# Attention phase: double-buffering the per-segment row maxima between the score-row reductions and the per-block maximum

A Trainium2 kernel in raw Bass, reviewed for correctness before it was run.

## The reference

~~~python
import numpy as np
import jax
import jax.numpy as jnp
def _softmax(x, axis=-1):
    return jax.nn.softmax(x, axis=axis)
def _gelu(x):
    return jax.nn.gelu(x, approximate=True)
def _silu(x):
    return jax.nn.silu(x)
def _sigmoid(x):
    return jax.nn.sigmoid(x)
def _layernorm(x, axis=-1, eps=1e-05):
    m = jnp.mean(x, axis=axis, keepdims=True)
    v = jnp.var(x, axis=axis, keepdims=True)
    return (x - m) / jnp.sqrt(v + eps)
def _scatter_add(tgt, idx, src, axis=0):
    return tgt.at[idx].add(src)
def _segment_sum(src, seg, n):
    return jax.ops.segment_sum(src, seg, n)
kernel_name = 'mk_seq_postln_d1_jaxref_r4_2034ee'
def setup_inputs(seed: int=0):
    np.random.seed(seed)
    _w = jnp.asarray
    def _L0_attn_setup():
        import jax, jax.numpy as jnp
        import numpy as np
        import math
        N_HEAD = 16
        N_EMBD = 256
        HEAD_D = N_EMBD // N_HEAD
        BASE = 2500
        def rope(Y):
            d = Y.shape[-1]
            t = Y.shape[-2]
            theta = BASE ** (-2.0 * jnp.arange(d // 2, dtype=Y.dtype) / d)
            theta2 = jnp.concatenate([theta, theta], axis=0)
            pos = jnp.arange(1, t + 1, dtype=Y.dtype)
            C = pos[:, None] * theta2[None, :]
            cos, sin = (jnp.cos(C), jnp.sin(C))
            Y2 = jnp.concatenate([-Y[..., d // 2:], Y[..., :d // 2]], axis=-1)
            return Y * cos + Y2 * sin
        key = jax.random.key(seed)
        ks = jax.random.split(key, 9)
        s = 0.02
        x = jax.random.normal(ks[0], (4, 512, N_EMBD), dtype=jnp.float32)
        Wq = jax.random.normal(ks[1], (N_EMBD, N_EMBD), dtype=jnp.float32) * s
        bq = jnp.zeros((N_EMBD,), dtype=jnp.float32)
        Wk = jax.random.normal(ks[2], (N_EMBD, N_EMBD), dtype=jnp.float32) * s
        bk = jnp.zeros((N_EMBD,), dtype=jnp.float32)
        Wv = jax.random.normal(ks[3], (N_EMBD, N_EMBD), dtype=jnp.float32) * s
        bv = jnp.zeros((N_EMBD,), dtype=jnp.float32)
        Wo = jax.random.normal(ks[4], (N_EMBD, N_EMBD), dtype=jnp.float32) * s
        bo = jnp.zeros((N_EMBD,), dtype=jnp.float32)
        return {'x': x, 'Wq': Wq, 'bq': bq, 'Wk': Wk, 'bk': bk, 'Wv': Wv, 'bv': bv, 'Wo': Wo, 'bo': bo}
    _L0_attn_in = _L0_attn_setup()
    def _L0_ffn_setup():
        import jax, jax.numpy as jnp
        import numpy as np
        D_IN, D_HID = (256, 1024)
        def _ternary(key, shape):
            return jax.random.randint(key, shape, -1, 2).astype(jnp.float32)
        def _tlin(x, w, s):
            return jnp.einsum('bsi,oi->bso', x, w) * s
        key = jax.random.key(seed)
        ks = jax.random.split(key, 12)
        inv = lambda fan: 1.0 / np.sqrt(fan).astype(np.float32)
        return {'x': jax.random.normal(ks[0], (4, 512, D_IN), dtype=jnp.float32), 'w1_w': _ternary(ks[1], (D_HID, D_IN)), 'w1_s': jax.random.uniform(ks[2], (D_HID,), dtype=jnp.float32) * inv(D_IN), 'w2_w': _ternary(ks[3], (D_HID, D_IN)), 'w2_s': jax.random.uniform(ks[4], (D_HID,), dtype=jnp.float32) * inv(D_IN), 'h1_w': _ternary(ks[5], (D_HID, D_HID)), 'h1_s': jax.random.uniform(ks[6], (D_HID,), dtype=jnp.float32) * inv(D_HID), 'h2_w': _ternary(ks[7], (D_HID, D_HID)), 'h2_s': jax.random.uniform(ks[8], (D_HID,), dtype=jnp.float32) * inv(D_HID), 'w3_w': _ternary(ks[9], (D_IN, D_HID)), 'w3_s': jax.random.uniform(ks[10], (D_IN,), dtype=jnp.float32) * inv(D_HID)}
    _L0_ffn_in = _L0_ffn_setup()
    _d = {'L0_attn_x': _L0_attn_in['x'], 'L0_attn_Wq': _L0_attn_in['Wq'], 'L0_attn_bq': _L0_attn_in['bq'], 'L0_attn_Wk': _L0_attn_in['Wk'], 'L0_attn_bk': _L0_attn_in['bk'], 'L0_attn_Wv': _L0_attn_in['Wv'], 'L0_attn_bv': _L0_attn_in['bv'], 'L0_attn_Wo': _L0_attn_in['Wo'], 'L0_attn_bo': _L0_attn_in['bo'], 'L0_ffn_w1_w': _L0_ffn_in['w1_w'], 'L0_ffn_w1_s': _L0_ffn_in['w1_s'], 'L0_ffn_w2_w': _L0_ffn_in['w2_w'], 'L0_ffn_w2_s': _L0_ffn_in['w2_s'], 'L0_ffn_h1_w': _L0_ffn_in['h1_w'], 'L0_ffn_h1_s': _L0_ffn_in['h1_s'], 'L0_ffn_h2_w': _L0_ffn_in['h2_w'], 'L0_ffn_h2_s': _L0_ffn_in['h2_s'], 'L0_ffn_w3_w': _L0_ffn_in['w3_w'], 'L0_ffn_w3_s': _L0_ffn_in['w3_s']}
    _x0 = _d['L0_attn_x']
    _d['L0_attn_x'] = jax.random.normal(jax.random.fold_in(jax.random.key(seed), 1), (1, 4096, 256), dtype=_x0.dtype)
    del _x0
    return _d
def reference(L0_attn_x, L0_attn_Wq, L0_attn_bq, L0_attn_Wk, L0_attn_bk, L0_attn_Wv, L0_attn_bv, L0_attn_Wo, L0_attn_bo, L0_ffn_w1_w, L0_ffn_w1_s, L0_ffn_w2_w, L0_ffn_w2_s, L0_ffn_h1_w, L0_ffn_h1_s, L0_ffn_h2_w, L0_ffn_h2_s, L0_ffn_w3_w, L0_ffn_w3_s):
    def _L0_attn_ref(x, Wq, bq, Wk, bk, Wv, bv, Wo, bo):
        import jax, jax.numpy as jnp
        import numpy as np
        import math
        N_HEAD = 16
        N_EMBD = 256
        HEAD_D = N_EMBD // N_HEAD
        BASE = 2500
        def rope(Y):
            d = Y.shape[-1]
            t = Y.shape[-2]
            theta = BASE ** (-2.0 * jnp.arange(d // 2, dtype=Y.dtype) / d)
            theta2 = jnp.concatenate([theta, theta], axis=0)
            pos = jnp.arange(1, t + 1, dtype=Y.dtype)
            C = pos[:, None] * theta2[None, :]
            cos, sin = (jnp.cos(C), jnp.sin(C))
            Y2 = jnp.concatenate([-Y[..., d // 2:], Y[..., :d // 2]], axis=-1)
            return Y * cos + Y2 * sin
        b, t, _ = x.shape
        def split_heads(y):
            return y.reshape(b, t, N_HEAD, HEAD_D).transpose(0, 2, 1, 3)
        q = split_heads(x @ Wq.T + bq)
        k = split_heads(x @ Wk.T + bk)
        v = split_heads(x @ Wv.T + bv)
        q, k = (rope(q), rope(k))
        scale = math.sqrt(HEAD_D)
        att = jnp.einsum('bhqd,bhkd->bhqk', q, k) / scale
        mask = jnp.tril(jnp.ones((t, t), dtype=bool))
        att = jnp.where(mask, att, -jnp.inf)
        att = jax.nn.softmax(att, axis=-1)
        y = jnp.einsum('bhqk,bhkd->bhqd', att, v)
        y = y.transpose(0, 2, 1, 3).reshape(b, t, N_EMBD)
        return y @ Wo.T + bo
    def _L0_ffn_ref(x, w1_w, w1_s, w2_w, w2_s, h1_w, h1_s, h2_w, h2_s, w3_w, w3_s):
        import jax, jax.numpy as jnp
        import numpy as np
        D_IN, D_HID = (256, 1024)
        def _ternary(key, shape):
            return jax.random.randint(key, shape, -1, 2).astype(jnp.float32)
        def _tlin(x, w, s):
            return jnp.einsum('bsi,oi->bso', x, w) * s
        h = jax.nn.silu(_tlin(x, w1_w, w1_s)) * _tlin(x, w2_w, w2_s)
        h = jax.nn.gelu(_tlin(h, h1_w, h1_s), approximate=False)
        h = jax.nn.gelu(_tlin(h, h2_w, h2_s), approximate=False)
        return _tlin(h, w3_w, w3_s)
    x = L0_attn_x
    x = _layernorm(x + _L0_attn_ref(x, L0_attn_Wq, L0_attn_bq, L0_attn_Wk, L0_attn_bk, L0_attn_Wv, L0_attn_bv, L0_attn_Wo, L0_attn_bo), axis=-1)
    x = _layernorm(x + _L0_ffn_ref(x, L0_ffn_w1_w, L0_ffn_w1_s, L0_ffn_w2_w, L0_ffn_w2_s, L0_ffn_h1_w, L0_ffn_h1_s, L0_ffn_h2_w, L0_ffn_h2_s, L0_ffn_w3_w, L0_ffn_w3_s), axis=-1)
    return x
_drawn_inputs = setup_inputs
def setup_inputs(seed=0):
    import zlib
    import numpy as np
    out = dict(_drawn_inputs(seed))
    spreads = {'L0_attn_bq': (0.0, 0.8),
     'L0_attn_bk': (0.0, 0.8),
     'L0_attn_bv': (0.0, 0.1),
     'L0_attn_bo': (0.0, 0.1)}
    factors = {'L0_attn_Wq': 8.0,
     'L0_attn_Wk': 8.0,
     'L0_attn_Wv': 8.0,
     'L0_ffn_w1_w': 8.0,
     'L0_ffn_w1_s': 8.0,
     'L0_ffn_w2_w': 8.0,
     'L0_ffn_w2_s': 8.0,
     'L0_ffn_h1_w': 8.0,
     'L0_ffn_h1_s': 8.0,
     'L0_ffn_h2_w': 8.0,
     'L0_ffn_h2_s': 8.0,
     'L0_ffn_w3_w': 8.0,
     'L0_ffn_w3_s': 8.0}
    for name, (base, spread) in spreads.items():
        noise = np.random.default_rng([zlib.crc32(name.encode()), seed]).standard_normal(out[name].shape)
        drawn = base * np.exp(spread * noise) if base else spread * noise
        out[name] = jnp.asarray(drawn.astype(out[name].dtype))
    for name, factor in factors.items():
        out[name] = (out[name] * factor).astype(out[name].dtype)
    return out
~~~

## The kernel before

This version failed with a data race:

~~~text
RaceCondition: Single-core race (core 0)
WRITE(at_segmax) without proper synchronization with prior op READ(at_segmax) which is DVE instruction #211, but this WRITE is only synchronized with DVE instructions through #210.
Prior Instruction I-13203 : DVE TensorReduce wait:S[at_rows_taken]>=8 out=[dt.float32@at_negmax_set:[[32, 128], [1, 16]]] in=[dt.float32@at_segmax_set:[[128, 128], [8, 16], [1, 1]]] op=AluOpType.max axis=AxisListType.X negate=True  update:S[at_negmax_ready]++1
Current Instruction I-13205 : DVE TensorReduce wait:S[at_rows_ready]>=9 out=[dt.float32@at_segmax_set:[[128, 128], [64, 2]]] in=[dt.float32@at_row0_set:[[1024, 128], [512, 2], [1, 512]]] op=AluOpType.max axis=AxisListType.X  update:S[at_rows_taken]++1
~~~

Parts that the change does not touch are left out, as marked.

~~~python
import concourse.bass as bass
from concourse import mybir
from contextlib import ExitStack
import numpy as np
F32 = mybir.dt.float32
F32R = mybir.dt.float32r
BF16 = mybir.dt.bfloat16
ACT = mybir.ActivationFunctionType
ALU = mybir.AluOpType
AX = mybir.AxisListType
P = 128
T = 4096
D = 256
DH = D // P
HEADS = 16
HD = D // HEADS
CH = 512
NCH = T // CH
TPC = CH // P
NT = T // P
QUAD = 4
NQUAD = HEADS // QUAD
F = 1024
FK = F // P
VW = HD + 1
VROW = HEADS * VW + (32 - VW)
PARTS = 2
TERMS = [(0, 0), (0, 1), (1, 0)]
RING_R = 2
RING_K = 3
RING_P = 4
VALUE_LAG = 2
SROWS = HD * len(TERMS)
MASKED = -1e30
EPS = 1e-5
def project(nc, io, qp_d, kp_d, ones_d, v_d):
    with ExitStack() as ctx:
        def sb(name, shape, dt=F32):
            return ctx.enter_context(nc.sbuf_tensor("pr_" + name, shape, dt))
        def sem(name):
            return ctx.enter_context(nc.semaphore("pr_" + name))
# ... lines 42 to 58 left out
        main_ps = [ctx.enter_context(nc.psum_tensor(f"pr_main{i}", [P, CH], F32)) for i in range(2)]
        rot_ps = [ctx.enter_context(nc.psum_tensor(f"pr_rot{i}", [P, CH], F32)) for i in range(2)]
        v_ps = [ctx.enter_context(nc.psum_tensor(f"pr_v{i}", [P, 2, D], F32)) for i in range(2)]
# ... lines 62 to 76 left out
        PAIRS = 2 * DH
# ... lines 78 to 124 left out
            dve.sem_inc(pair_taken, 2)
            dve.sem_inc(v_taken, 2)
            dve.wait_ge(weights_loaded, 6 * 16)
            nc.vector.tensor_scalar(wq[:, :, :], wq[:, :, :], HD ** -0.5, None, ALU.mult).then_inc(weights_ready, 1)
            nc.vector.tensor_scalar(bias[:, 0:2 * DH], bias[:, 0:2 * DH], HD ** -0.5, None,
                                    ALU.mult).then_inc(weights_ready, 1)
            dve.wait_ge(weights_ready, 2)
            for w, wr in ((wq, wqr), (wk, wkr)):
                src = w[:, :, :].rearrange("p c (h e d) -> p (c h) e d", e=2, d=HD // 2)
                dst = wr[:, :, :].rearrange("p c (h e d) -> p (c h) e d", e=2, d=HD // 2)
                nc.vector.tensor_scalar(dst[:, :, 0, :], src[:, :, 1, :], -1.0, None, ALU.mult).then_inc(weights_ready, 1)
                nc.vector.tensor_copy(dst[:, :, 1, :], src[:, :, 0, :]).then_inc(weights_ready, 1)
            for i in range(2):
                b = bias[:, (2 * i + 1) * DH:(2 * i + 2) * DH]
                nc.vector.tensor_scalar(b, b, sign[:, 0:1], None, ALU.mult).then_inc(step, 1)
            dve.wait_ge(step, 2)
            dve.wait_ge(v_ones, 1)
            with dve.Fori(0, NCH // 2) as it:
                for u in range(2):
                    dve.wait_ge(tables_loaded[u], it * 32 + 32)
                    for i in range(2):
                        for half in range(DH):
                            m = PAIRS * u + DH * i + half
                            s = half
                            b0 = 2 * DH * i + half
                            steps = it * (2 * 2 * PAIRS) + 2 * m + 2
                            dve.wait_ge(pair_ready, it * 2 * PAIRS + m + 1)
                            nc.vector.scalar_tensor_tensor(out=t1[:, :], in0=main_ps[s][:, :], scalar=bias[:, b0:b0 + 1],
                                                           in1=cos[:, u, :], op0=ALU.add, op1=ALU.mult)
                            nc.vector.scalar_tensor_tensor(out=t2[:, :], in0=rot_ps[s][:, :],
                                                           scalar=bias[:, b0 + DH:b0 + DH + 1], in1=sin[:, u, :],
                                                           op0=ALU.add, op1=ALU.mult).then_inc(pair_taken, 1)
                            dve.wait_ge(pair_taken, it * 2 * PAIRS + m + 1 + 2)
                            nc.vector.tensor_tensor(full[:, :], t1[:, :], t2[:, :], ALU.add).then_inc(step, 1)
                            dve.wait_ge(step, steps + 1)
                            dve.wait_ge(parts_stored[s], it * 128 + 32 * (2 * u + i) + 32)
                            nc.vector.tensor_copy(parts[:, s, 0, :], full[:, :]).then_inc(step, 1)
                            dve.wait_ge(step, steps + 2)
                            nc.vector.tensor_tensor(parts[:, s, 1, :], full[:, :], parts[:, s, 0, :].bitcast(F32),
                                                    ALU.subtract).then_inc(parts_ready, 1)
                        dve.wait_ge(v_ready, it * 4 + 2 * u + i + 1)
                        dve.wait_ge(v_stored[i], it * 64 + 32 * u + 32)
                        for j in range(2):
                            last = nc.vector.tensor_tensor(
                                vals[:, i, j, :, 0:HD], v_ps[i][:, j, :].rearrange("p (h d) -> p h d", d=HD),
                                bv[:, :].rearrange("p (h d) -> p h d", d=HD), ALU.add)
                        last.then_inc(v_taken, 1)
        @block.sync
        def _(sp):
            for s in range(2):
                sp.sem_inc(parts_stored[s], 32)
                sp.sem_inc(v_stored[s], 32)
            sp.wait_ge(ones_ready, 1)
            sp.dma_start(ones_d.rearrange("a p (x t) -> (a p x) t", t=P), ones[:, :]).then_inc(ones_stored, 16)
            with sp.Fori(0, NCH // 2) as it:
                for u in range(2):
                    for i, dst in enumerate((qp_d, kp_d)):
                        for half in range(DH):
                            m = PAIRS * u + DH * i + half
                            sp.wait_ge(parts_ready, it * 2 * PAIRS + m + 1)
                            for a in range(PARTS):
                                sp.dma_start(dst[a, half * P:(half + 1) * P, bass.ts(it * 2 + u, CH)],
                                             parts[:, half, a, :].bitcast(F32)).then_inc(parts_stored[half], 16)
                        sp.wait_ge(v_taken, it * 4 + 2 * u + i + 1 + 2)
                        for j in range(2):
                            sp.dma_start(v_d[:, :, it * 2 + u, 2 * i + j, :].rearrange("q p e -> p q e"),
                                         vals[:, i, j, :, :].rearrange("p (q h) e -> p q (h e)", q=NQUAD)
                                         ).then_inc(v_stored[i], 16)
            for s in range(2):
                sp.wait_ge(parts_stored[s], 32 * (PAIRS * NCH // 2 + 1))
                sp.wait_ge(v_stored[s], 32 * (NCH + 1))
            sp.wait_ge(ones_stored, 16)
def attend_plan():
    blocks = []
    for quad in range(NQUAD):
        blocks += [(quad, c) for c in (range(NCH) if quad % 2 == 0 else reversed(range(NCH)))]
    rows = [(n, i, p, s) for n, (_, c) in enumerate(blocks) for i in range(TPC) for p in range(2) for s in range(c + 1)]
    groups = [(n, j) for n, (_, c) in enumerate(blocks) for j in range(TPC * (c + 1))]
    return blocks, rows, groups
def row_width(c, i, s):
    return CH if s < c else (i + 1) * P
def interleave(blocks, rows, groups):
    last_row = {n: r for r, (n, _, _, _) in enumerate(rows)}
    before = []
    pe = dve = act = 0.0
    row_end, key_end, max_ready = [], [], {}
    r = k = 0
    while k < QUAD * len(groups):
        n, j = groups[k // QUAD]
        key_at = key_end[k - RING_K] if k >= RING_K else 0.0
        row_at = row_end[r - RING_R] if r >= RING_R else 0.0
        if r <= last_row[n] or (r < len(rows) and row_at <= max(pe, key_at, max_ready[n]) and row_at <= max(key_at, max_ready[n])):
            m, i, p, s = rows[r]
            w = row_width(blocks[m][1], i, s)
            pe = max(pe, row_at) + 0.6 * w + 30.0
            dve = max(dve, pe + 200.0) + 2 * w * 1.04 + 60.0
            row_end.append(dve)
            if r == last_row[m]:
                max_ready[m] = dve + 9000.0
            r += 1
            continue
        before.append(r)
        w = min(CH, CH - (j * P - blocks[n][1] * CH))
        pe = max(pe, key_at, max_ready[n]) + 0.45 * w + 30.0
        act = max(act, pe + 200.0) + w * 0.833 + 90.0
        key_end.append(act)
        if k % QUAD == QUAD - 1:
            pe += 950.0
        k += 1
    return before
def attend(nc, io, qp_d, kp_d, ones_d, v_d, max_d, o_d):
    blocks, rows, groups = attend_plan()
    before = interleave(blocks, rows, groups)
    NB = len(blocks)
    NG = len(groups)
    NR = len(rows)
    last_row = {n: r for r, (n, _, _, _) in enumerate(rows)}
    last_group = {n: g for g, (n, _) in enumerate(groups)}
    diagonal = [g for g, (n, j) in enumerate(groups) if j >= TPC * blocks[n][1]]
    diagonals_to = {g: d + 1 for d, g in enumerate(diagonal)}
    out_after = {min(g + VALUE_LAG, NG - 1): n for n, g in last_group.items()}
    with ExitStack() as ctx:
        def sb(name, shape, dt=F32):
            return ctx.enter_context(nc.sbuf_tensor("at_" + name, shape, dt))
        def sem(name):
            return ctx.enter_context(nc.semaphore("at_" + name))
        qst = [sb(f"q_stack{u}", [P, 2, T], F32R) for u in range(2)]
        kst = [sb(f"k_stack{u}", [P, 2, T], F32R) for u in range(2)]
        vq = [sb(f"values{u}", [P, NT * QUAD * VW + 32 - VW]) for u in range(2)]
        probs = sb("probs", [P, RING_P, QUAD, CH])
        outs = sb("outs", [P, 2, CH])
        ident32 = sb("ident32", [P, P])
        mask32 = sb("mask32", [P, P])
        ident = sb("ident", [P, P], BF16)
        mask = sb("mask", [P, P], BF16)
        segmax = sb("segmax", [P, 2 * 2 * TPC, NCH])
        negmax = sb("negmax", [P, 2, 2 * 2 * TPC])
        negparts = sb("negparts", [P, 2, 2, 2, 2 * TPC], F32R)
        negrows = sb("negrows", [P, 2, 32])
        row_ps = [ctx.enter_context(nc.psum_tensor(f"at_row{i}", [P, 2, CH], F32)) for i in range(RING_R)]
        key_ps = [ctx.enter_context(nc.psum_tensor(f"at_key{i}", [P, CH], F32)) for i in range(RING_K)]
        o_ps = ctx.enter_context(nc.psum_tensor("at_o", [P, CH], F32))
        consts_loaded = sem("consts_loaded")
        consts_ready = sem("consts_ready")
        pad_ready = sem("pad_ready")
        first_loaded = [sem(f"first_loaded{c}") for c in range(NCH)]
        stacks_loaded = [sem(f"stacks_loaded{q}") for q in range(NQUAD)]
        ones_loaded = [sem(f"ones_loaded{u}") for u in range(2)]
        values_loaded = [sem(f"values_loaded{q}") for q in range(NQUAD)]
        rows_ready = sem("rows_ready")
        rows_taken = sem("rows_taken")
        negmax_ready = sem("negmax_ready")
        high_ready = sem("high_ready")
        negparts_ready = sem("negparts_ready")
        negrows_ready = sem("negrows_ready")
        max_spilled = sem("max_spilled")
        max_stored = [sem(f"max_stored{i}") for i in range(4)]
        keys_ready = sem("keys_ready")
        probs_ready = sem("probs_ready")
        masked = sem("masked")
        probs_used = sem("probs_used")
        out_taken = sem("out_taken")
        out_stored = [sem(f"out_stored{i}") for i in range(2)]
        block = ctx.enter_context(nc.Block())
        @block.gpsimd
        def _(pool):
            def split(n):
                half = n % 2
                pool.wait_ge(negmax_ready, n + 1)
                if n >= 2:
                    pool.wait_ge(negrows_ready, n - 1)
                source = negmax[:, half, :].rearrange("p (b x) -> p b x", b=2)
                nc.gpsimd.tensor_copy(negparts[:, half, :, 0, :], source).then_inc(high_ready, 1)
                pool.wait_ge(high_ready, n + 1)
                nc.gpsimd.tensor_tensor(negparts[:, half, :, 1, :], source, negparts[:, half, :, 0, :].bitcast(F32),
                                        ALU.subtract).then_inc(negparts_ready, 1)
            def cut(g):
                n, j = groups[g]
                q0 = j * P - blocks[n][1] * CH
                pool.wait_ge(probs_ready, QUAD * (g + 1))
                tile = probs[:, g % RING_P, :, q0:q0 + P]
                nc.gpsimd.affine_select(tile, tile, pattern=[[0, QUAD], [1, P]], compare_op=ALU.is_ge, fill=0.0,
                                        base=0, channel_multiplier=-1).then_inc(masked, 1)
            for u in range(2):
                nc.gpsimd.memset(vq[u][:, NT * QUAD * VW:], 0.0).then_inc(pad_ready, 1)
            done = 0
            for g in range(NG):
                for h in range(QUAD):
                    for r in range(done, before[QUAD * g + h]):
                        if r == last_row[rows[r][0]]:
                            split(rows[r][0])
                    done = before[QUAD * g + h]
                if g in diagonals_to:
                    cut(g)
        @block.sync
        def _(sp):
            def load_stacks(u, quad, t0, t1, loaded):
                q_v = qp_d.rearrange("a (q p b d) t -> a q b d p t", q=NQUAD, p=2, b=2, d=HD)
                k_v = kp_d.rearrange("a (q p b d) t -> a q b d p t", q=NQUAD, p=2, b=2, d=HD)
                for b in range(2):
                    for r, (qa, ka) in enumerate(TERMS):
                        part = slice(64 * b + r * HD, 64 * b + (r + 1) * HD)
                        sp.dma_start(qst[u][part, :, t0:t1].bitcast(F32), q_v[qa, quad, b, :, :, t0:t1]).then_inc(loaded, 16)
                        sp.dma_start(kst[u][part, :, t0:t1].bitcast(F32), k_v[ka, quad, b, :, :, t0:t1]).then_inc(loaded, 16)
            def load_values(u, quad):
                sp.dma_start(vq[u][:, 0:NT * QUAD * VW], v_d[quad].rearrange("p n i e -> p (n i e)")
                             ).then_inc(values_loaded[quad], 16)
            def load_ones(u):
                for b in range(2):
                    sp.dma_start(kst[u][64 * b + SROWS:64 * b + SROWS + 2, :, :].bitcast(F32), ones_d
                                 ).then_inc(ones_loaded[u], 16)
            def store_max(n):
                u, c = blocks[n][0] % 2, blocks[n][1]
                sp.wait_ge(negrows_ready, n + 1)
                for k in range(TPC):
                    sp.dma_start(max_d[n].rearrange("b a p (i k x) -> (b a p i) k x", k=4, x=32)[:, k, :],
                                 negrows[32 * k:32 * k + 32, n % 2, :]).then_inc(max_spilled, 16)
                sp.wait_ge(max_spilled, 64 * (n + 1))
                if n >= 4:
                    sp.wait_ge(max_stored[n % 4], 32 * (n // 4))
                for b in range(2):
                    sp.dma_start(qst[u][64 * b + SROWS:64 * b + SROWS + 2, :, c * CH:(c + 1) * CH].bitcast(F32), max_d[n, b]
                                 ).then_inc(max_stored[n % 4], 16)
            def store_out(n):
                quad, c = blocks[n]
                sp.wait_ge(out_taken, n + 1)
                sp.dma_start(o_d[c, quad, :, :], outs[:, n % 2, :]).then_inc(out_stored[n % 2], 16)
            sp.dma_start(ident32[:, :], io["ident"]).then_inc(consts_loaded, 16)
            sp.dma_start(mask32[:, :], io["mask"]).then_inc(consts_loaded, 16)
            load_stacks(0, 0, 0, CH, first_loaded[0])
            load_ones(0)
            load_values(0, 0)
            for c in range(1, NCH):
                load_stacks(0, 0, c * CH, (c + 1) * CH, first_loaded[c])
            load_ones(1)
            load_stacks(1, 1, 0, T, stacks_loaded[1])
            load_values(1, 1)
            done = 0
            for g in range(NG):
                for h in range(QUAD):
                    for r in range(done, before[QUAD * g + h]):
                        n = rows[r][0]
                        if r == last_row[n]:
                            store_max(n)
                    done = before[QUAD * g + h]
                if g in out_after:
                    store_out(out_after[g])
                    quad, c = blocks[out_after[g]]
                    if out_after[g] % NCH == NCH - 1 and quad + 2 < NQUAD:
                        sp.wait_ge(probs_used, last_group[out_after[g]] + 1)
                        load_stacks(quad % 2, quad + 2, 0, T, stacks_loaded[quad + 2])
                        load_values(quad % 2, quad + 2)
            for i in range(2):
                sp.wait_ge(out_stored[i], 16 * (NB // 2))
            sp.wait_ge(consts_loaded, 32)
        @block.tensor
        def _(pe):
            def row_unit(r):
                n, i, p, s = rows[r]
                quad, c = blocks[n]
                u = quad % 2
                w = row_width(c, i, s)
                q = slice(c * CH + i * P, c * CH + (i + 1) * P)
                k = slice(s * CH, s * CH + w)
                bank = row_ps[r % RING_R]
                if r >= RING_R:
                    pe.wait_ge(rows_taken, r - RING_R + 1)
                for b in range(2):
                    part = slice(64 * b, 64 * b + SROWS)
                    last = nc.tensor.matmul(bank[:, b, 0:w], qst[u][part, p, q], kst[u][part, p, k],
                                            start=True, stop=(s < c))
                if s == c:
                    for b in range(2):
                        last = nc.tensor.matmul(bank[:, b, w - P:w], mask[:, :], ident[:, :], start=False, stop=True)
                last.then_inc(rows_ready, 1)
            def key_unit(g, h):
                n, j = groups[g]
                quad, c = blocks[n]
                u = quad % 2
                p, b = h // 2, h % 2
                m = QUAD * g + h
                q0 = max(0, j * P - c * CH)
                part = slice(64 * b, 64 * b + SROWS + 2)
                if m >= RING_K:
                    pe.wait_ge(probs_ready, m - RING_K + 1)
                nc.tensor.matmul(key_ps[m % RING_K][:, q0:CH], kst[u][part, p, j * P:(j + 1) * P],
                                 qst[u][part, p, c * CH + q0:(c + 1) * CH], start=True, stop=True).then_inc(keys_ready, 1)
            def values(g):
                n, j = groups[g]
                quad, c = blocks[n]
                u = quad % 2
                q0 = max(0, j * P - c * CH)
                if j == 0 and n > 0:
                    pe.wait_ge(out_taken, n)
                if j == 0 and n % NCH == 0:
                    pe.wait_ge(values_loaded[quad], 16)
                pe.wait_ge(probs_ready, QUAD * (g + 1))
                if g in diagonals_to:
                    pe.wait_ge(masked, diagonals_to[g])
                for h in range(QUAD):
                    at = j * QUAD * VW + h * VW
                    last = nc.tensor.matmul(o_ps[32 * h:32 * h + 32, q0:CH], vq[u][:, at:at + 32],
                                            probs[:, g % RING_P, h, q0:CH], start=(j == 0), stop=(g == last_group[n]))
                last.then_inc(probs_used, 1)
            pe.wait_ge(consts_ready, 2)
            pe.wait_ge(pad_ready, 2)
            done = 0
            for g, (n, j) in enumerate(groups):
                for h in range(QUAD):
                    for r in range(done, before[QUAD * g + h]):
                        m, i, p, s = rows[r]
                        if (i, p, s) == (0, 0, 0):
                            quad, c = blocks[m]
                            if quad == 0:
                                pe.wait_ge(first_loaded[c], 12 * 16)
                            elif m % NCH == 0:
                                pe.wait_ge(stacks_loaded[quad], 12 * 16)
                        row_unit(r)
                    done = before[QUAD * g + h]
                    if j == 0 and h == 0:
                        pe.wait_ge(max_stored[n % 4], 32 * (n // 4 + 1))
                        if n % NCH == 0 and n < 2 * NCH:
                            pe.wait_ge(ones_loaded[n // NCH], 32)
                    key_unit(g, h)
                if g >= VALUE_LAG:
                    values(g - VALUE_LAG)
            for g in range(NG - VALUE_LAG, NG):
                values(g)
        @block.vector
        def _(dve):
            def finish(n):
                c = blocks[n][1]
                dve.wait_ge(rows_taken, last_row[n] + 1)
                nc.vector.tensor_reduce(negmax[:, n % 2, :], segmax[:, :, 0:c + 1], op=ALU.max, axis=AX.X, negate=True
                                        ).then_inc(negmax_ready, 1)
            def turn(n):
                dve.wait_ge(negparts_ready, n + 1)
                if n >= 2:
                    dve.wait_ge(max_spilled, 64 * (n - 1))
                nc.vector.transpose(negrows[:, n % 2, :],
                                    negparts[:, n % 2, :, :, :].rearrange("p b a x -> p (b a x)").bitcast(F32)
                                    ).then_inc(negrows_ready, 1)
            dve.wait_ge(consts_loaded, 32)
            nc.vector.tensor_copy(ident[:, :], ident32[:, :]).then_inc(consts_ready, 1)
            nc.vector.tensor_copy(mask[:, :], mask32[:, :]).then_inc(consts_ready, 1)
            turn_at = {}
            for r, (n, i, p, s) in enumerate(rows):
                w = row_width(blocks[n][1], i, s)
                x = p * TPC + i
                dve.wait_ge(rows_ready, r + 1)
                nc.vector.tensor_reduce(segmax[:, x:x + 2 * TPC + 1:2 * TPC, s], row_ps[r % RING_R][:, :, 0:w],
                                        op=ALU.max, axis=AX.X).then_inc(rows_taken, 1)
                if r == last_row[n]:
                    finish(n)
                    turn_at[min(r + 3, NR - 1)] = n
                if r in turn_at:
                    turn(turn_at[r])
        @block.scalar
        def _(act):
            def take_out(n):
                act.wait_ge(probs_used, last_group[n] + 1)
                if n >= 2:
                    act.wait_ge(out_stored[n % 2], 16 * (n // 2))
                nc.scalar.activation(outs[:, n % 2, :], o_ps[:, :], ACT.Copy).then_inc(out_taken, 1)
            for g, (n, j) in enumerate(groups):
                q0 = max(0, j * P - blocks[n][1] * CH)
                if g >= RING_P:
                    act.wait_ge(probs_used, g - RING_P + 1)
                for h in range(QUAD):
                    m = QUAD * g + h
                    act.wait_ge(keys_ready, m + 1)
                    nc.scalar.activation(probs[:, g % RING_P, h, q0:CH], key_ps[m % RING_K][:, q0:CH], ACT.Exp
                                         ).then_inc(probs_ready, 1)
                if g in out_after:
                    take_out(out_after[g])
def widen(nc, io, o_d, x1_d, h2_d):
    with ExitStack() as ctx:
        def sb(name, shape, dt=F32):
            return ctx.enter_context(nc.sbuf_tensor("wi_" + name, shape, dt))
        def sem(name):
            return ctx.enter_context(nc.semaphore("wi_" + name))
        w1 = [sb(f"w1_{a}", [P, DH, F], F32R) for a in "hl"]
        w2 = [sb(f"w2_{a}", [P, DH, F], F32R) for a in "hl"]
        h1w = [sb(f"h1w_{a}", [P, FK, F], F32R) for a in "hl"]
        wo = sb("wo", [P, NQUAD, D])
        spread_den = sb("spread_den", [P, P])
        ident = sb("ident", [P, P])
        stage = sb("stage", [P, 2, F])
        bo = sb("bo", [P, D])
        s1 = sb("s1", [P, FK])
        s2 = sb("s2", [P, FK])
        hs = sb("hs", [P, FK])
        o = sb("o", [P, 2, NQUAD, CH])
        x = sb("x", [P, 2, TPC, D])
        recip = sb("recip", [P, 2, CH])
        x1 = sb("x1", [P, TPC, D])
        stats = sb("stats", [P, TPC, 6])
        mv = sb("mv", [P, TPC, 2])
        var = sb("var", [P, TPC])
        power = sb("power", [P, TPC])
        rstd = sb("rstd", [P, TPC])
        x1t = [sb(f"x1t_{a}", [P, 2, DH, CH], F32R) for a in "hl"]
        silu = sb("silu", [P, 2, CH])
        gated = sb("gated", [P, 2, CH])
        h1 = [sb(f"h1_{a}", [P, FK, CH], F32R) for a in "hl"]
        h2 = sb("h2", [P, 2, CH])
        fb = [ctx.enter_context(nc.psum_tensor(f"wi_f{i}", [P, CH], F32)) for i in range(4)]
        pb = [ctx.enter_context(nc.psum_tensor(f"wi_p{i}", [P, CH], F32)) for i in range(2)]
        consts_loaded = sem("consts_loaded")
        wo_zero = sem("wo_zero")
        staged = [sem(f"staged{s}") for s in range(2)]
        weight_split = sem("weight_split")
        power_ready = sem("power_ready")
        o_loaded = [sem(f"o_loaded{u}") for u in range(2)]
        x_loaded = [sem(f"x_loaded{u}") for u in range(2)]
        den_ready = sem("den_ready")
        den_taken = sem("den_taken")
        y_ready = sem("y_ready")
        proj_ready = sem("proj_ready")
        step = sem("step")
        stats_passed = sem("stats_passed")
        var_ready = sem("var_ready")
        rstd_ready = sem("rstd_ready")
        x1_ready = sem("x1_ready")
        x1_stored = sem("x1_stored")
        turned = sem("turned")
        x1t_high = sem("x1t_high")
        x1t_ready = sem("x1t_ready")
        pair_ready = sem("pair_ready")
        silu_ready = sem("silu_ready")
        pair_taken = sem("pair_taken")
        h1_high = sem("h1_high")
        h1_ready = sem("h1_ready")
        hid_ready = sem("hid_ready")
        hid_taken = sem("hid_taken")
        h2_stored = [sem(f"h2_stored{s}") for s in range(2)]
        NORM = 4
        pieces = []
        for name, w, n in (("w1T", w1, DH), ("w2T", w2, DH), ("h1T", h1w, FK)):
            pieces += [(name, k, w[0][:, k, :], w[1][:, k, :]) for k in range(n)]
        NPIECE = len(pieces)
        block = ctx.enter_context(nc.Block())
        def chunks(engine, body):
            with engine.Fori(0, NCH // 2 - 1) as it:
                for u in range(2):
                    body(it * 2 + u, u, True, True)
            body(NCH - 2, 0, True, False)
            body(NCH - 1, 1, False, False)
        def o_count(m, u):
            return (m + (2 - u)) * 8
        @block.gpsimd
        def _(pool):
            nc.gpsimd.memset(wo[:, :, :], 0.0).then_inc(wo_zero, 1)
            nc.gpsimd.memset(power[:, :], -0.5).then_inc(power_ready, 1)
            pool.wait_ge(power_ready, 1)
            def inverse_root(m):
                pool.wait_ge(var_ready, m + 1)
                nc.gpsimd.tensor_tensor(rstd[:, :], var[:, :], power[:, :], ALU.pow).then_inc(rstd_ready, 1)
            inverse_root(0)
            with pool.Fori(0, NCH - 1) as n:
                inverse_root(n + 1)
        @block.sync
        def _(sp):
            sp.dma_start(spread_den[:, :], io["spread"]).then_inc(consts_loaded, 16)
            sp.dma_start(ident[:, :], io["ident"]).then_inc(consts_loaded, 16)
            sp.dma_start(bo[:, :], io["bo"].partition_broadcast(P)).then_inc(consts_loaded, 16)
            for dst, src in ((s1, "s1"), (s2, "s2"), (hs, "hs1")):
                sp.dma_start(dst[:, :], io[src]).then_inc(consts_loaded, 16)
            sp.wait_ge(wo_zero, 1)
            for h in range(QUAD):
                sp.dma_start(wo[32 * h:32 * h + HD, :, :],
                             io["WoT"].rearrange("(q h d) o -> h d q o", q=NQUAD, d=HD)[h]).then_inc(consts_loaded, 16)
            def load(n, u):
                sp.dma_start(o[:, u, :, :], o_d[n].rearrange("q p t -> p q t")).then_inc(o_loaded[u], 16)
                sp.dma_start(x[:, u, :, :], io["x"].rearrange("(n i p) d -> n p i d", i=TPC, p=P)[n]
                             ).then_inc(x_loaded[u], 16)
            load(0, 0)
            load(1, 1)
            def store_x1(m):
                sp.wait_ge(x1_ready, m * TPC + TPC)
                sp.dma_start(x1_d[m], x1[:, :, :]).then_inc(x1_stored, 16)
            sp.sem_inc(x1_stored, 16)
            for s in range(2):
                sp.sem_inc(h2_stored[s], 16)
            store_x1(0)
            def body(n, u, prepare, fetch):
# ... lines 611 to 622 left out
        def _(pe):
            def prepare_den(m, u, q):
# ... lines 625 to 628 left out
                else:
                    pe.wait_ge(den_taken, m * NQUAD + q - 1)
                nc.tensor.matmul(pb[q % 2][:, :], spread_den[:, :], o[:, u, q, :], start=True, stop=True
                                 ).then_inc(den_ready, 1)
            def prepare_proj(m, u):
# ... lines 634 to 784 left out
def narrow(nc, io, x1_d, h2_d, out):
    with ExitStack() as ctx:
        def sb(name, shape, dt=F32):
            return ctx.enter_context(nc.sbuf_tensor("na_" + name, shape, dt))
        def sem(name):
            return ctx.enter_context(nc.semaphore("na_" + name))
# ... lines 791 to 806 left out
        hb = [ctx.enter_context(nc.psum_tensor(f"na_h{i}", [P, CH], F32)) for i in range(4)]
        yb = [ctx.enter_context(nc.psum_tensor(f"na_y{i}", [P, CH], F32)) for i in range(2)]
# ... lines 809 to 828 left out
        NORM = 3
        pieces = [("h2T", k, h2w[0][:, k, :], h2w[1][:, k, :]) for k in range(FK)]
        pieces += [("w3T", g, w3[0][:, 4 * g:4 * g + 4, :], w3[1][:, 4 * g:4 * g + 4, :]) for g in range(FK // 4)]
        NPIECE = len(pieces)
        block = ctx.enter_context(nc.Block())
        def chunks(engine, body):
            with engine.Fori(0, NCH // 2 - 1) as it:
                for u in range(2):
                    body(it * 2 + u, u, True, True)
            body(NCH - 2, 0, True, False)
            body(NCH - 1, 1, False, False)
        def h2_count(m, u):
# ... lines 841 to 979 left out
_SHAPES = {
# ... lines 981 to 987 left out
def build(nc, io, out):
    qp_d = nc.dram_tensor("q_parts", [PARTS, D, T], F32, kind="Internal").ap()
    kp_d = nc.dram_tensor("k_parts", [PARTS, D, T], F32, kind="Internal").ap()
    ones_d = nc.dram_tensor("ones", [2, 2, T], F32, kind="Internal").ap()
    v_d = nc.dram_tensor("values", [NQUAD, P, NCH, TPC, QUAD * VW], F32, kind="Internal").ap()
    max_d = nc.dram_tensor("maxima", [NQUAD * NCH, 2, 2, 2, CH], F32, kind="Internal").ap()
    o_d = nc.dram_tensor("outputs", [NCH, NQUAD, P, CH], F32, kind="Internal").ap()
    x1_d = nc.dram_tensor("x1", [NCH, P, TPC, D], F32, kind="Internal").ap()
    h2_d = nc.dram_tensor("hidden2", [NCH, P, FK, CH], F32, kind="Internal").ap()
# ... lines 997 to 1000 left out
def shape_constants():
    theta = np.float32(2500.0) ** (np.float32(-2.0) * np.arange(HD // 2, dtype=np.float32) / np.float32(HD))
    angle = np.arange(1, T + 1, dtype=np.float32)[None, :] * np.tile(theta, P // (HD // 2))[:, None]
# ... lines 1004 to 1014 left out
def kernel(**inputs):
# ... lines 1016 to 1023 left out
    arrays = dict(
        shape_constants(),
        x=x,
        xT=x.reshape(NCH, CH, DH, P).transpose(0, 3, 2, 1),
        bias=np.concatenate([columns(v) for b in ("L0_attn_bq", "L0_attn_bk") for v in (a[b], exchanged(a[b]))], axis=1),
        bv=a["L0_attn_bv"], bo=a["L0_attn_bo"],
        WqT=a["L0_attn_Wq"].T, WkT=a["L0_attn_Wk"].T, WvT=a["L0_attn_Wv"].T, WoT=a["L0_attn_Wo"].T,
# ... lines 1031 to 1036 left out
    io = {k: nc.dram_tensor("in_" + k, s, F32, kind="ExternalInput").ap() for k, s in _SHAPES.items()}
    out = nc.dram_tensor("out", [T, D], F32, kind="ExternalOutput").ap()
# ... lines 1039 to 1042 left out
~~~

## The change

The attention phase reduces each score row segment into `segmax`, then folds a block's segments into `negmax` once the block's last row is in. The change gives `segmax` a second half, selected by `n % 2`. The Vector engine can then reduce the first rows of block n+1 while the fold of block n still reads its own half. No new wait is added, because the fold of block n+1 already waits on a row count that comes after the fold of block n.

~~~diff
--- before.py
+++ after.py
@@ -256,9 +256,9 @@
         ident32 = sb("ident32", [P, P])
         mask32 = sb("mask32", [P, P])
         ident = sb("ident", [P, P], BF16)
         mask = sb("mask", [P, P], BF16)
-        segmax = sb("segmax", [P, 2 * 2 * TPC, NCH])
+        segmax = sb("segmax", [P, 2, 2 * 2 * TPC, NCH])
         negmax = sb("negmax", [P, 2, 2 * 2 * TPC])
         negparts = sb("negparts", [P, 2, 2, 2, 2 * TPC], F32R)
         negrows = sb("negrows", [P, 2, 32])
         row_ps = [ctx.enter_context(nc.psum_tensor(f"at_row{i}", [P, 2, CH], F32)) for i in range(RING_R)]
@@ -454,9 +454,9 @@
         def _(dve):
             def finish(n):
                 c = blocks[n][1]
                 dve.wait_ge(rows_taken, last_row[n] + 1)
-                nc.vector.tensor_reduce(negmax[:, n % 2, :], segmax[:, :, 0:c + 1], op=ALU.max, axis=AX.X, negate=True
+                nc.vector.tensor_reduce(negmax[:, n % 2, :], segmax[:, n % 2, :, 0:c + 1], op=ALU.max, axis=AX.X, negate=True
                                         ).then_inc(negmax_ready, 1)
             def turn(n):
                 dve.wait_ge(negparts_ready, n + 1)
                 if n >= 2:
@@ -471,9 +471,9 @@
             for r, (n, i, p, s) in enumerate(rows):
                 w = row_width(blocks[n][1], i, s)
                 x = p * TPC + i
                 dve.wait_ge(rows_ready, r + 1)
-                nc.vector.tensor_reduce(segmax[:, x:x + 2 * TPC + 1:2 * TPC, s], row_ps[r % RING_R][:, :, 0:w],
+                nc.vector.tensor_reduce(segmax[:, n % 2, x:x + 2 * TPC + 1:2 * TPC, s], row_ps[r % RING_R][:, :, 0:w],
                                         op=ALU.max, axis=AX.X).then_inc(rows_taken, 1)
                 if r == last_row[n]:
                     finish(n)
                     turn_at[min(r + 3, NR - 1)] = n
~~~

## The check

The check is the build for the chip, then a run in the instruction-level simulator with its race detector on. The run must end, and the outputs must be finite and agree with the reference within bounds. The ways it can end:

A. it passes
B. a data race: two accesses to the same memory (SBUF, PSUM or DRAM) that nothing orders, a PSUM bank conflict among them
C. a semaphore race: a wait that different increments can meet, or an increment or clear that is not ordered with a wait and can change what the wait sees
D. deadlock or hang: instructions wait on each other for ever, whether the build finds the cycle, the simulator stops, or the run times out
E. NaN or inf turns up in an output or on the way
F. wrong values: finite, but they differ from the reference by more than the check allows
G. a read of memory that was never written or still holds another tile's data, or an access out of bounds
H. the build refuses the kernel: no space, an operand or instruction that the hardware rules do not allow, or a check of the builder such as low-precision accumulation
I. the chip stops the program with an error

## The review, before the run

**The reported race on `segmax`.** `finish(n)` read `segmax`, and the next row overwrote cells of it. The only ordering in hand was `dve.wait_ge(rows_taken, last_row[n] + 1)`, which covers the row before `finish(n)` but not `finish(n)` itself. Rows of block n+1 now go to the other half.

Reuse comes at block n+2. Before its first row, DVE has run `finish(n+1)`, which waits for `rows_taken >= last_row[n+1] + 1`. That increment belongs to a DVE instruction issued after `finish(n)`. The report counts synchronisation "through" an instruction number, so this wait covers `finish(n)`. The Trainium skill's VectorE page says AWS's compiler treats a same-engine read-after-write as needing a semaphore; the pair here is a write-after-read, and a semaphore wait is present here.

**Shapes.** `segmax` is [P, 2, 16, 8]. `x:x + 2*TPC + 1:2*TPC` selects x and x+8; for x=7 the stop is 16, inside the axis. The output stays [P, 2] with step 64. `finish` reads [P, 16, c+1]. Every cell of that range is written in the same block by the (i, p, s) loop, so nothing uninitialised is read. SBUF grows by 512 bytes per partition to roughly 185 KiB.

**The rest of the maximum chain, which the early stop never exercised.**
- `negmax[n%2]`: `finish(n)` follows `turn(n-2)`, whose `negparts_ready >= n-1` covers both Pool reads. Safe.
- `negparts`: `split(n)` waits `negrows_ready >= n-1`, so `turn(n-2)` has read it. Safe.
- `negrows`: `turn(n)` waits `max_spilled >= 64*(n-1)`. SP finishes all four DMAs of each block before the next. Safe.
- `max_d`: SP waits `64*(n+1)` before reading back. `max_stored[n%4]` gets 32 per block and is gated by `32*(n//4)`. Safe.
- Layout: the transpose gives row (b a p i) and token i·128 + 32k + x, which matches the `max_d` view.

**Deadlock.** `turn(n)` sits three rows after `last_row[n]`, so PE must issue those rows before waiting on `max_stored`. `interleave` keeps adding rows until `row_at` passes `max_ready[n]`, 9000 ns after the last row. A full row costs about 1125 ns on DVE, and `row_at` lags by two rows, so about ten full rows would be added. The final turn is clamped to `NR - 1`.

The model settles near two rows per group. Quad 2's first row (576) therefore falls well after group 145, where its stack load is placed. Quad 3's row 864 likewise falls well after its load at group 289. Pool's `cut(g)` waits only for keys whose rows need splits already placed ahead of it.

**PSUM.** The eight banks are two row tiles of two banks, three key banks and `o_ps`. Rows wait `rows_taken >= r-1`; keys wait `probs_ready >= m-2`. `values` waits `out_taken >= n` at `j == 0`. Each head of `o_ps` starts its own 32-partition quadrant, which the PSUM skill page treats as independent.

**Other buffers.**
- `probs`: ACT waits `probs_used >= g-3`, and PE waits `masked` before reading a diagonal group. Safe.
- `outs`: `out_stored[n%2] >= 16*(n//2)` matches one 16-count store per block. Safe.
- Quad reloads of `qst`, `kst` and `vq`: SP waits `probs_used` for the old quad's last group. The ones rows are not overwritten. Safe.
- `vq`: the last slice ends at 2159+32 = 2191, exactly the allocated width, and the tail is memset. Safe.

**Numerics.** Future keys inside the first diagonal tile are exponentiated before `affine_select` zeroes them. Scores have a spread near 7, so an exponent above 88 is very unlikely. The high and low parts of the maximum are both added in the key matmul.

**Least trust.** The run stopped at row 8 of the attention phase, and most of `widen` and `narrow` is not shown. A separate race or value error there cannot be excluded. Inside `attend`, the weakest link is that reuse of a `segmax` half depends on a wait in the following block's `finish` rather than one at the write. By the ordering above it holds.

Chances: A 0.69, B 0.12, C 0.02, D 0.04, E 0.02, F 0.06, G 0.02, H 0.02, I 0.01.

Forecast: A

## The result

The version produced NaN or inf.

~~~text
NonfiniteError: dt.float32@at_key0_set:[[512, 128], [1, 512]]_acted has 2 nonfinite elements, 0.0030517578125%
~~~

## The repair

A later version passed the same check. Against the failing version:

~~~diff
--- before.py
+++ after.py
@@ -234,20 +234,18 @@
     return before
 def attend(nc, io, qp_d, kp_d, ones_d, v_d, max_d, o_d):
     blocks, rows, groups = attend_plan()
     before = interleave(blocks, rows, groups)
     NB = len(blocks)
     NG = len(groups)
     NR = len(rows)
     last_row = {n: r for r, (n, _, _, _) in enumerate(rows)}
     last_group = {n: g for g, (n, _) in enumerate(groups)}
-    diagonal = [g for g, (n, j) in enumerate(groups) if j >= TPC * blocks[n][1]]
-    diagonals_to = {g: d + 1 for d, g in enumerate(diagonal)}
     out_after = {min(g + VALUE_LAG, NG - 1): n for n, g in last_group.items()}
     with ExitStack() as ctx:
         def sb(name, shape, dt=F32):
             return ctx.enter_context(nc.sbuf_tensor("at_" + name, shape, dt))
         def sem(name):
             return ctx.enter_context(nc.semaphore("at_" + name))
         qst = [sb(f"q_stack{u}", [P, 2, T], F32R) for u in range(2)]
         kst = [sb(f"k_stack{u}", [P, 2, T], F32R) for u in range(2)]
         vq = [sb(f"values{u}", [P, NT * QUAD * VW + 32 - VW]) for u in range(2)]
@@ -275,53 +273,43 @@
         rows_taken = sem("rows_taken")
         negmax_ready = sem("negmax_ready")
         high_ready = sem("high_ready")
         negparts_ready = sem("negparts_ready")
         negrows_ready = sem("negrows_ready")
         max_spilled = sem("max_spilled")
         max_stored = [sem(f"max_stored{i}") for i in range(4)]
         keys_ready = sem("keys_ready")
         probs_ready = sem("probs_ready")
-        masked = sem("masked")
         probs_used = sem("probs_used")
         out_taken = sem("out_taken")
         out_stored = [sem(f"out_stored{i}") for i in range(2)]
         block = ctx.enter_context(nc.Block())
         @block.gpsimd
         def _(pool):
             def split(n):
                 half = n % 2
                 pool.wait_ge(negmax_ready, n + 1)
                 if n >= 2:
                     pool.wait_ge(negrows_ready, n - 1)
                 source = negmax[:, half, :].rearrange("p (b x) -> p b x", b=2)
                 nc.gpsimd.tensor_copy(negparts[:, half, :, 0, :], source).then_inc(high_ready, 1)
                 pool.wait_ge(high_ready, n + 1)
                 nc.gpsimd.tensor_tensor(negparts[:, half, :, 1, :], source, negparts[:, half, :, 0, :].bitcast(F32),
                                         ALU.subtract).then_inc(negparts_ready, 1)
-            def cut(g):
-                n, j = groups[g]
-                q0 = j * P - blocks[n][1] * CH
-                pool.wait_ge(probs_ready, QUAD * (g + 1))
-                tile = probs[:, g % RING_P, :, q0:q0 + P]
-                nc.gpsimd.affine_select(tile, tile, pattern=[[0, QUAD], [1, P]], compare_op=ALU.is_ge, fill=0.0,
-                                        base=0, channel_multiplier=-1).then_inc(masked, 1)
             for u in range(2):
                 nc.gpsimd.memset(vq[u][:, NT * QUAD * VW:], 0.0).then_inc(pad_ready, 1)
             done = 0
             for g in range(NG):
                 for h in range(QUAD):
                     for r in range(done, before[QUAD * g + h]):
                         if r == last_row[rows[r][0]]:
                             split(rows[r][0])
                     done = before[QUAD * g + h]
-                if g in diagonals_to:
-                    cut(g)
         @block.sync
         def _(sp):
             def load_stacks(u, quad, t0, t1, loaded):
                 q_v = qp_d.rearrange("a (q p b d) t -> a q b d p t", q=NQUAD, p=2, b=2, d=HD)
                 k_v = kp_d.rearrange("a (q p b d) t -> a q b d p t", q=NQUAD, p=2, b=2, d=HD)
                 for b in range(2):
                     for r, (qa, ka) in enumerate(TERMS):
                         part = slice(64 * b + r * HD, 64 * b + (r + 1) * HD)
                         sp.dma_start(qst[u][part, :, t0:t1].bitcast(F32), q_v[qa, quad, b, :, :, t0:t1]).then_inc(loaded, 16)
@@ -401,32 +389,34 @@
                 n, j = groups[g]
                 quad, c = blocks[n]
                 u = quad % 2
                 p, b = h // 2, h % 2
                 m = QUAD * g + h
                 q0 = max(0, j * P - c * CH)
                 part = slice(64 * b, 64 * b + SROWS + 2)
                 if m >= RING_K:
                     pe.wait_ge(probs_ready, m - RING_K + 1)
-                nc.tensor.matmul(key_ps[m % RING_K][:, q0:CH], kst[u][part, p, j * P:(j + 1) * P],
-                                 qst[u][part, p, c * CH + q0:(c + 1) * CH], start=True, stop=True).then_inc(keys_ready, 1)
+                bank = key_ps[m % RING_K]
+                last = nc.tensor.matmul(bank[:, q0:CH], kst[u][part, p, j * P:(j + 1) * P],
+                                        qst[u][part, p, c * CH + q0:(c + 1) * CH], start=True, stop=(j < TPC * c))
+                if j >= TPC * c:
+                    last = nc.tensor.matmul(bank[:, q0:q0 + P], ident[:, :], mask[:, :], start=False, stop=True)
+                last.then_inc(keys_ready, 1)
             def values(g):
                 n, j = groups[g]
                 quad, c = blocks[n]
                 u = quad % 2
                 q0 = max(0, j * P - c * CH)
                 if j == 0 and n > 0:
                     pe.wait_ge(out_taken, n)
                 if j == 0 and n % NCH == 0:
                     pe.wait_ge(values_loaded[quad], 16)
                 pe.wait_ge(probs_ready, QUAD * (g + 1))
-                if g in diagonals_to:
-                    pe.wait_ge(masked, diagonals_to[g])
                 for h in range(QUAD):
                     at = j * QUAD * VW + h * VW
                     last = nc.tensor.matmul(o_ps[32 * h:32 * h + 32, q0:CH], vq[u][:, at:at + 32],
                                             probs[:, g % RING_P, h, q0:CH], start=(j == 0), stop=(g == last_group[n]))
                 last.then_inc(probs_used, 1)
             pe.wait_ge(consts_ready, 2)
             pe.wait_ge(pad_ready, 2)
             done = 0
             for g, (n, j) in enumerate(groups):
~~~

## Which parts matter

Each of these was run through the same check:

- only the part of the repair at lines 317 to 318 (from `if g in diagonals_to:`) of the failing version: produced NaN or inf, as before
- only the part of the repair at lines 410 to 411 (from `nc.tensor.matmul(key_ps[m % RING_K][:, q0:CH], kst[u][part, p, j * P:(`) of the failing version: passed the check
- only the part of the repair at lines 422 to 423 (from `if g in diagonals_to:`) of the failing version: produced NaN or inf, as before

## Why

The fault is in how the diagonal key tiles are masked. It is not in the `segmax` change.

`row_unit` adds the mask before the maximum is taken: `nc.tensor.matmul(bank[:, b, w - P:w], mask[:, :], ident[:, :], start=False, stop=True)`. The maximum stored for a query therefore covers only keys at or before it.

`key_unit` recomputes the scores minus that maximum for a whole 128-key tile and adds no mask. ScalarE then applies `ACT.Exp` to `key_ps[m % RING_K][:, q0:CH]`, future keys included. For a visible key the argument is about zero or less. For a future key no line shown bounds it, and fp32 exp becomes inf above about 88.7. Only afterwards does `cut(g)`, which waits for `probs_ready`, write 0.0 over those cells. By then the simulator has already objected to the activation output.

The message fits. Two elements out of 128 × 512 = 65536 are 0.0030517578125%, so the checked access is a full-width one on `at_key0`, which means q0 = 0.

The run of lines 317 to 318 alone narrows the place. With the `cut` calls gone, nothing increments `masked`. `values(0)` comes after the key units of groups 0, 1 and 2 in PE order, and it waits for `masked` to reach 1. PE cannot go past it, so only those three groups' keys are ever computed. That run still produced NaN or inf.

Groups 1 and 2 have q0 = 128 and 256, so the full width points to group 0: the first 512 queries against the first 128 keys, with the future keys only among the first 128 queries. Bank 0 there holds unit m = 0 or m = 3. Those first 128 queries have the fewest visible keys, and query 0 has only its own, so their maxima can be very low. This assumes the part run stopped at the same place as the failing run.

The lines that cure it are the replacement at 410 to 411. On a diagonal tile they add `nc.tensor.matmul(bank[:, q0:q0 + P], ident[:, :], mask[:, :], start=False, stop=True)` before `keys_ready` is incremented. That part alone passed. The operands are swapped against `row_unit` because this tile is key by query.

This also shows that the two bad scores were finite. Adding a large negative number to an inf or NaN would not have made the exponential finite. So the cells lay in the masked triangle, and exp overflowed there. The cure is real: the overflow no longer occurs, and exp of the masked cells is zero.

Lines 317 to 318 alone and lines 422 to 423 alone left the failure in place. Removing `cut`, `masked`, `diagonal` and `diagonals_to` is clean-up of a pass that the added mask makes redundant.

The `segmax` halves only let the run go further. In DVE order `turn(0)` comes after row 10, so every key activation follows row 8, where the earlier race was reported. The repair leaves those lines alone, and the repaired version passed with the race detector on.

Not settled: the size of the two arguments, which queries they belong to, and whether m was 0 or 3. Whether the failing version would have given right final outputs had the finiteness check been absent was not run.

## On a chip

Probably only the checker objects: PE waits for `masked` before it reads a diagonal tile, and by the code `cut` replaces the masked cells with 0.0, so the overflowed values would not reach `o_ps`. This rests on the code and on reading `affine_select` as a replacement rather than a multiplication; no chip run is shown, and the skill pages do not say what a finite overflow of exp yields there.

## The review in hindsight

The review found the place and the mechanism, then closed it with a guess: "Scores have a spread near 7, so an exponent above 88 is very unlikely." It gave E 0.02 and forecast A. The spread describes one typical score. What matters is the largest future score minus the causal maximum, for the worst query, over every masked cell of the diagonal tiles.

No line shown bounds that difference. `row_unit` masks before the maximum and `key_unit` does not mask at all, so the subtracted maximum does not cover all the cells being exponentiated. Query 0 has a single visible key, whose score may be far below zero. The check also asks for finite values on the way, so a later `affine_select` does not excuse an inf. The sentence needed a bound from the code, and none is printed.

The review was right that the `segmax` halves and the wait in the following `finish` order the reuse; the repaired version keeps those lines and passed.

## What to carry to other kernels

When a softmax subtracts a maximum, check that the maximum covers every cell that is then exponentiated. If the maximum is taken over masked scores, check that the masked cells are masked or otherwise bounded before exp; zeroing afterwards can let an inf appear first, which the simulator refuses. A typical spread of the data is not a bound: look at the rows with the fewest visible entries. A run that stopped early at a race says nothing about the stages after it.
